# A change to a kernel

A Trainium2 kernel in Tile for eight cores. Each change is traced through the code before it is run; then its result is given, and at the end why.

## The reference

~~~python
import numpy as np
import jax
import jax.numpy as jnp
def _softmax(x, axis=-1):
    return jax.nn.softmax(x, axis=axis)
def _gelu(x):
    return jax.nn.gelu(x, approximate=True)
def _silu(x):
    return jax.nn.silu(x)
def _sigmoid(x):
    return jax.nn.sigmoid(x)
def _layernorm(x, axis=-1, eps=1e-05):
    m = jnp.mean(x, axis=axis, keepdims=True)
    v = jnp.var(x, axis=axis, keepdims=True)
    return (x - m) / jnp.sqrt(v + eps)
def _scatter_add(tgt, idx, src, axis=0):
    return tgt.at[idx].add(src)
def _segment_sum(src, seg, n):
    return jax.ops.segment_sum(src, seg, n)
kernel_name = 'mk_adj_resnorm_d1_adj_r2_1f7e69'
def setup_float32(seed: int=0):
    np.random.seed(seed)
    _w = jnp.asarray
    def _rec_inputs():
        import jax
        import jax.numpy as jnp
        _gk = jax.random.key(0)
        x = -0.0001071 + 1.001 * jax.random.normal(jax.random.fold_in(_gk, 1), (8, 1500, 64), jnp.float32)
        _w = (1.0 + jnp.arange(1500, dtype=jnp.float32)) ** (-0.5)
        _w = _w / _w.mean()
        _pij = jnp.clip(0.0106667 * _w[:, None] * _w[None, :], 0.0, 1.0)
        _a = jax.random.uniform(jax.random.fold_in(_gk, 2), (8, 1500, 1500)) < _pij
        _af = _a.astype(jnp.float32)
        adj = _af
        return (x, adj)
    x, adj = _rec_inputs()
    def _L0_gnn_setup():
        import jax, jax.numpy as jnp
        import numpy as np
        B, N, F = (2, 1500, 64)
        H, OUT, ATT = (4, 16, 16)
        DENSITY = 0.01
        key = jax.random.key(0)
        ks = jax.random.split(key, 6)
        h = jax.random.normal(ks[0], (B, N, F), dtype=jnp.float32)
        a = (jax.random.uniform(ks[1], (B, N, N)) < DENSITY).astype(jnp.float32)
        glorot = lambda k, shape: jax.random.uniform(k, shape, jnp.float32, -1.0, 1.0) * jnp.sqrt(6.0 / (shape[-2] + shape[-1]))
        kernel = glorot(ks[2], (H, F, OUT))
        attention_kernel = glorot(ks[3], (H, F, ATT))
        attention_kernel_2 = glorot(ks[4], (H, F, ATT))
        bias = jax.random.normal(ks[5], (1, 1, H, OUT), dtype=jnp.float32) * 0.01
        return {'h': h, 'a': a, 'kernel': kernel, 'attention_kernel': attention_kernel, 'attention_kernel_2': attention_kernel_2, 'bias': bias}
    _L0_gnn_all = _L0_gnn_setup()
    _L0_gnn_in = {k: v for k, v in _L0_gnn_all.items() if k in ('kernel', 'attention_kernel', 'attention_kernel_2', 'bias')}
    del _L0_gnn_all
    return {'x': x, 'adj': adj, 'L0_gnn_kernel': _L0_gnn_in['kernel'], 'L0_gnn_attention_kernel': _L0_gnn_in['attention_kernel'], 'L0_gnn_attention_kernel_2': _L0_gnn_in['attention_kernel_2'], 'L0_gnn_bias': _L0_gnn_in['bias']}
def reference_float32(x, adj, L0_gnn_kernel, L0_gnn_attention_kernel, L0_gnn_attention_kernel_2, L0_gnn_bias):
    import jax
    import jax.numpy as jnp
    def _L0_gnn_ref(h, a, kernel, attention_kernel, attention_kernel_2, bias):
        import jax, jax.numpy as jnp
        import numpy as np
        B, N, F = (2, 1500, 64)
        H, OUT, ATT = (4, 16, 16)
        DENSITY = 0.01
        feats = jnp.einsum('bnf,hfo->bhno', h, kernel)
        f_self = jnp.einsum('bnf,hfd->hbnd', h, attention_kernel)
        f_other = jnp.einsum('bnf,hfd->hbdn', h, attention_kernel_2)
        a_h = a[None]
        scores = jnp.einsum('hbnd,hbdm->hbnm', f_self, f_other)
        masked = a_h * scores
        masked = jnp.where(masked >= 0, masked, 0.2 * masked)
        masked = masked / jnp.sqrt(jnp.float32(ATT))
        masked = masked + jnp.where(a_h == 0, jnp.float32(-1000000000.0), jnp.float32(0.0))
        attn = jax.nn.softmax(masked, axis=-1)
        attn = attn * jnp.where(a_h == 0, jnp.float32(0.0), jnp.float32(1.0))
        attn = jnp.transpose(attn, (1, 0, 2, 3))
        node_features = jnp.einsum('bhnm,bhmo->bhno', attn, feats)
        node_features = node_features + jnp.transpose(bias, (0, 2, 1, 3))
        node_features = jax.nn.relu(node_features)
        node_features = jnp.transpose(node_features, (0, 2, 1, 3))
        return node_features.reshape(-1, N, H * OUT)
    x = _layernorm(x + _L0_gnn_ref(x, adj, L0_gnn_kernel, L0_gnn_attention_kernel, L0_gnn_attention_kernel_2, L0_gnn_bias), axis=-1)
    return x
_drawn_inputs = setup_float32
def setup_float32(seed=0):
    import zlib
    import numpy as np
    out = dict(_drawn_inputs(seed))
    spreads = {}
    factors = {'L0_gnn_bias': 7.56}
    for name, (base, spread) in spreads.items():
        noise = np.random.default_rng([zlib.crc32(name.encode()), seed]).standard_normal(out[name].shape)
        drawn = base * np.exp(spread * noise) if base else spread * noise
        out[name] = jnp.asarray(drawn.astype(out[name].dtype))
    for name, factor in factors.items():
        out[name] = (out[name] * factor).astype(out[name].dtype)
    return out
def setup_inputs():
    return {k: jnp.asarray(v).astype(jnp.bfloat16) for k, v in setup_float32(0).items()}
def reference(**inputs):
    out = reference_float32(**{k: v.astype(jnp.float32) for k, v in inputs.items()})
    return jax.tree.map(lambda v: v.astype(jnp.bfloat16), out)
~~~

## The kernel

This version passes the check below.

~~~python
import concourse.bass as bass
import concourse.tile as tile
from concourse import mybir
F32 = mybir.dt.float32
BF16 = mybir.dt.bfloat16
ACTF = mybir.ActivationFunctionType
OP = mybir.AluOpType
AX = mybir.AxisListType
ET = mybir.EngineType
N = 1500
NT = 12
CH = [(0, 512), (512, 512), (1024, 476)]
MS = [min(128 * t, N - 128) for t in range(NT)]
PSC = 2.0 ** -11
ESC = 0.2 / PSC
def input_shard_spec():
    b = ("core_a", "core_b", "hbm")
    return {"x": (b, None, None), "adj": (b, None, None)}
def _units():
    pats = {
        0: [2, 2, "ft0", 2, 2, "fo1", 2, 2, "ft1", 2, 2, "fo2", 2, 2, "ft2", 2, 2, 2, "fs1", 2, 2, 2, "fs2",
            2, 2, 2, 1, 2, 2, 2, 1, 2],
        1: [2, 2, 1, 2, 2, 2, 1, 2, 2, 2, "T0", 2, 2, 2, 1, 2, 2, 2, 1, 2, 2, 2, 1, 2, 2, 2, 1, 2],
        2: [2, 2, 1, 2, 2, 2, 1, 2, 2, 2, "T1", 2, 2, 2, 1, 2, 2, 2, 1, 2, 2, 2, 1, 2, 2, 2, 1, 2],
    }
    units = []
    for c in range(3):
        heads = [(t, h) for t in range(NT) for h in (0, 2, 1, 3)]
        for it in pats[c]:
            if isinstance(it, int):
                take, heads = heads[:it], heads[it:]
                if take:
                    units.append(("H", c, take))
            elif it[0] == "T":
                units.append(("T", int(it[1])))
            else:
                units.append(("P", it[:2], int(it[2])))
        while heads:
            take, heads = heads[:2], heads[2:]
            units.append(("H", c, take))
    return units
def kernel(tc, ins, outs):
    nc = tc.nc
    x, adj = ins["x"], ins["adj"]
    kern, k1, k2, bias = (ins["L0_gnn_kernel"], ins["L0_gnn_attention_kernel"],
                          ins["L0_gnn_attention_kernel_2"], ins["L0_gnn_bias"])
    out = outs[0]
    with (
        tc.sbuf_pool(name="const", bufs=1) as cp,
        tc.sbuf_pool(name="work", bufs=3) as wp,
        tc.sbuf_pool(name="fin", bufs=2) as fp,
        tc.psum_pool(name="z2", bufs=3) as z2p,
        tc.psum_pool(name="z1", bufs=1) as z1p,
        tc.psum_pool(name="ap", bufs=1) as ap_,
        tc.manual_schedule(engines={ET.PE, ET.Activation, ET.DVE}),
    ):
        xn = cp.tile([128, 3, 4, 64], BF16, name="xn")
        ws = cp.tile([65, 4, 32], BF16, name="ws")
        wo = cp.tile([65, 4, 32], BF16, name="wo")
        wf = cp.tile([65, 4, 32], BF16, name="wf")
        nc.vector.memset(ws[:], 0.0)
        nc.vector.memset(wo[:], 0.0)
        nc.vector.memset(wf[:], 0.0)
        nc.sync.dma_start(out=xn[:, 0:2].rearrange("p c j f -> p c (j f)"),
                          in_=x[0, 0:1024, :].rearrange("(c p j) f -> p c (j f)", c=2, j=4))
        nc.sync.dma_start(out=wo[0:64, :, 0:16], in_=k2[:, :, :].rearrange("h f d -> f h d"))
        nc.sync.dma_start(out=ws[0:64, :, 0:16], in_=k1[:, :, :].rearrange("h f d -> f h d"))
        nc.sync.dma_start(out=xn[0:119, 2], in_=x[0, 1024:1500, :].rearrange("(p j) f -> p j f", j=4))
        nc.gpsimd.dma_start(out=wf[0:64, :, 0:16], in_=kern[:, :, :].rearrange("h f d -> f h d"))
        nc.gpsimd.dma_start(out=wf[64:65, :, 0:16], in_=bias[0, :, :, :])
        at = cp.tile([128, NT, 1504], BF16, name="at")
        atx = cp.tile([128, NT, 16], BF16, name="atx")
        first = [(0, 1), (1, 4), (4, 8), (8, 11)]
        rest = [(0, 4), (4, 8), (8, 11)]
        for ci, (n0, n1) in enumerate(((0, 512), (512, 1024), (1024, 1488))):
            for b0, b1 in (first if ci == 0 else rest):
                nc.sync.dma_start_transpose(out=at[:, b0:b1, n0:n1], in_=adj[0, n0:n1, 128 * b0:128 * b1])
            nc.sync.dma_start_transpose(out=at[:, 11:12, n0:n1], in_=adj[0, n0:n1, N - 128:N])
        nc.sync.dma_start_transpose(out=atx[:, 0:11, :], in_=adj[0, N - 16:N, 0:1408])
        nc.sync.dma_start_transpose(out=atx[:, 11:12, :], in_=adj[0, N - 16:N, N - 128:N])
        warm = cp.tile([128, 512], BF16, name="warm")
        nc.vector.memset(warm[:], 0.0)
        idb = cp.tile([128, 128], BF16, name="idb")
        nc.gpsimd.memset(idb[:], 0.0)
        nc.gpsimd.affine_select(out=idb[:], in_=idb[:], compare_op=OP.not_equal, fill=1.0, base=0,
                                pattern=[[-1, 128]], channel_multiplier=1)
        cc4 = cp.tile([128, 4], F32, name="cc4")
        nc.gpsimd.memset(cc4[:], 0.0)
        nc.gpsimd.affine_select(out=cc4[:], in_=cc4[:], compare_op=OP.not_equal, fill=-1.0625, base=-16,
                                pattern=[[-32, 4]], channel_multiplier=1)
        nc.gpsimd.tensor_copy(at[:, :, 1488:1500], atx[:, :, 4:16])
        ccol = cp.tile([128, 1], F32, name="ccol")
        nc.vector.reduce_sum(ccol[:], cc4[:], axis=AX.X)
        mask = [cp.tile([128, 1], F32, name=f"mask{i}") for i in range(2)]
        for i in range(2):
            for q in range(4):
                nc.vector.memset(mask[i][32 * q:32 * q + 32], 1.0 if q % 2 == i else 0.0)
        eshift = cp.tile([128, 1], F32, name="eshift")
        nc.vector.memset(eshift[:], ESC)
        epsc = cp.tile([128, 1], F32, name="epsc")
        nc.vector.memset(epsc[:], 1e-5)
        mhalf = cp.tile([128, 4], F32, name="mhalf")
        nc.vector.memset(mhalf[:], -0.5)
        nc.vector.memset(wo[64:65, :, 16:17], 1.0)
        nc.vector.memset(wf[64:65, :, 16:17], 1.0)
        xT = [cp.tile([65, 512], BF16, name=f"xT{c}") for c in range(3)]
        for c in range(3):
            nc.vector.memset(xT[c][64:65, :], 1.0)
        tb = cp.tile([65, 128], BF16, name="tb")
        fs1 = [cp.tile([128, 512], BF16, name=f"fs1{c}") for c in range(3)]
        fs2 = [cp.tile([128, 512], BF16, name=f"fs2{c}") for c in range(3)]
        fo = [[cp.tile([128, 512], BF16, name=f"fo{i}{c}") for c in range(3)] for i in range(2)]
        ft = [cp.tile([128, 4, 4, 32], BF16, name=f"ft{c}") for c in range(3)]
        res = [cp.tile([128, 4, 64], BF16, name=f"res{c}") for c in range(3)]
        nc.gpsimd.memset(res[2][:], 0.0)
        tl = cp.tile([128, 1], F32, name="tl")
        nc.scalar.activation(tl[:], epsc[:], ACTF.Exp, scale=-1.0)
        def flat(wt_):
            return wt_[:].rearrange("f h d -> f (h d)")
        wz = z2p.tile([128, 2, 512], F32, name="wz", tag="z2")
        def fill(n):
            for i in range(n):
                nc.tensor.matmul(wz[:, i % 2, :], lhsT=warm[:, 0:128], rhs=warm[:], start=True, stop=True)
        fill(6)
        pta = z1p.tile([64, 2, 128], BF16, name="pta", tag="z1")
        ptb = z2p.tile([64, 2, 128], BF16, name="ptb", tag="z2")
        pt12 = ap_.tile([64, 2, 4, 128], BF16, name="pt12", tag="agg")
        def trx(c, pt, js):
            w4 = CH[c][1] // 4
            for i, j in enumerate(js):
                nc.tensor.transpose(pt[:, i, 0:w4], xn[0:w4, c, j, :], idb[0:w4, 0:w4])
        def evx(eng, c, pt, js):
            w4 = CH[c][1] // 4
            o = xT[c][0:64, 0:4 * w4].rearrange("f (p j) -> f j p", j=4)[:, js[0]:js[-1] + 1]
            eng(o, pt[:, 0:len(js), 0:w4])
        def proj(dst, w_, c):
            w = CH[c][1]
            nc.tensor.matmul(dst[:, 0:w], lhsT=flat(w_), rhs=xT[c][:, 0:w], start=True, stop=True)
        def mkfs2(c):
            w = CH[c][1]
            nc.gpsimd.tensor_scalar(fs2[c][:, 0:w], fs1[c][:, 0:w], 0.25, ccol[:], OP.mult, OP.add)
        trx(0, pta, (0, 1))
        trx(0, ptb, (2, 3))
        trx(1, pt12[:, 0], range(4))
        evx(nc.vector.tensor_copy, 0, pta, (0, 1))
        evx(nc.scalar.copy, 0, ptb, (2, 3))
        pp0 = z2p.tile([128, 512], F32, name="pp0", tag="z2")
        pp1 = z1p.tile([128, 512], F32, name="pp1", tag="z1")
        proj(pp0, ws, 0)
        proj(pp1, wo, 0)
        trx(2, pt12[:, 1], range(4))
        nc.scalar.mul(fs1[0][:], pp0[:], PSC)
        nc.vector.tensor_scalar_mul(fo[0][0][:, 0:128], pp1[:, 0:128], mask[0][:])
        nc.vector.tensor_scalar_mul(fo[1][0][:, 0:128], pp1[:, 0:128], mask[1][:])
        mkfs2(0)
        def late0():
            nc.scalar.activation(fo[0][0][:, 128:512], pp1[:, 128:512], ACTF.Copy, scale=mask[0][:])
            nc.scalar.activation(fo[1][0][:, 128:512], pp1[:, 128:512], ACTF.Copy, scale=mask[1][:])
            evx(nc.scalar.copy, 1, pt12[:, 0], range(4))
            nc.vector.tensor_scalar_mul(tb[64:65, :], wf[64:65].rearrange("f h d -> f (h d)"), 1e-30)
        units = _units()
        U = len(units)
        s1 = [k for k, u in enumerate(units) if u[0] == "H" and len(u[2]) == 1]
        onact = set(s1[:-1])
        st = [dict() for _ in units]
        agg = [None] * 3
        asb = [None] * 3
        pending = []
        def mslice(t):
            if t < 11:
                return t // 4, 128 * (t % 4)
            return 2, MS[11] - 1024
        def emit_S(k):
            u = units[k]
            if u[0] == "H":
                _, c, hs = u
                w = CH[c][1]
                z = (z2p if len(hs) == 2 else z1p).tile([128, len(hs), 512], F32, name="z", tag=f"z{len(hs)}")
                st[k]["z"] = z
                for i, (t, h) in list(enumerate(hs)) * (3 if 1 < k < 14 else 2 if 1 < k < 28 else 1):
                    fc, o = mslice(t)
                    nc.tensor.matmul(z[:, i, 0:w], lhsT=fo[h % 2][fc][64 * (h // 2):64 * (h // 2) + 64, o:o + 128],
                                     rhs=fs1[c][64 * (h // 2):64 * (h // 2) + 64, 0:w], start=True, stop=True)
            elif u[0] == "P":
                z = z1p.tile([128, 512], F32, name="pz", tag="z1")
                st[k]["z"] = z
                if u[1] == "ft":
                    g = u[2]
                    for q in range(4):
                        fc, o = mslice(4 * g + q)
                        nc.tensor.matmul(z[:, 128 * q:128 * q + 128], lhsT=xT[fc][:, o:o + 128], rhs=flat(wf),
                                         start=True, stop=True)
                else:
                    proj(z, wo if u[1] == "fo" else ws, u[2])
            else:
                c = u[1]
                T = z1p.tile([128, 4, 4, 32], BF16, name="T", tag="z1")
                st[k]["z"] = T
                transT(c, T)
        def amask(k):
            _, c, hs = units[k]
            n0, w = CH[c]
            t0, t1 = hs[0][0], hs[-1][0]
            a = at[:, t0:t1 + 1, n0:n0 + w]
            if len(hs) == 2 and t0 == t1:
                a = a.broadcast_to((128, 2, w))
            return a
        def emit_relu(k):
            _, c, hs = units[k]
            w = CH[c][1]
            z = st[k]["z"]
            if k in onact:
                nc.scalar.activation(z[:, :, 0:w], z[:, :, 0:w], ACTF.Relu)
            else:
                nc.vector.scalar_tensor_tensor(z[:, :, 0:w], z[:, :, 0:w], 0.0, amask(k), OP.max, OP.add)
        def emit_S2(k):
            _, c, hs = units[k]
            w = CH[c][1]
            z = st[k]["z"]
            for i, (t, h) in enumerate(hs):
                fc, o = mslice(t)
                nc.tensor.matmul(z[:, i, 0:w], lhsT=fo[h % 2][fc][64 * (h // 2):64 * (h // 2) + 64, o:o + 128],
                                 rhs=fs2[c][64 * (h // 2):64 * (h // 2) + 64, 0:w], start=False, stop=True, skip_group_check=True)
        def emit_exp(k):
            _, c, hs = units[k]
            w = CH[c][1]
            z = st[k]["z"]
            L = len(hs)
            wt = wp.tile([128, L, 512], BF16, name="wt", tag=f"wt{L}", bufs=12 if L == 2 else 5)
            if k in onact:
                w0 = wp.tile([128, L, 512], BF16, name="w0", tag="w0", bufs=2)
                nc.scalar.activation(w0[:, :, 0:w], z[:, :, 0:w], ACTF.Exp, scale=ESC, bias=eshift[:])
                nc.gpsimd.tensor_tensor(wt[:, :, 0:w], w0[:, :, 0:w], amask(k), OP.mult)
            else:
                nc.scalar.activation(wt[:, :, 0:w], z[:, :, 0:w], ACTF.Exp, scale=ESC)
            st[k]["wt"] = wt
            for i, (t, h) in enumerate(hs):
                pending.append((k, c, t, h, wt[:, i, 0:w]))
        def emit_G(item):
            k, c, t, h, wv = item
            w = CH[c][1]
            if agg[c] is None:
                agg[c] = ap_.tile([128, 512], F32, name="agg", tag="agg")
                nc.tensor.matmul(agg[c][:, 0:w], lhsT=tb[64:65, :], rhs=xT[c][64:65, 0:w], start=True, stop=False,
                                 skip_group_check=True)
            if t == 11:
                lhsT = ft[2][:, 3, h, :]
            else:
                lhsT = ft[t // 4][:, t % 4, h, :]
            nc.tensor.matmul(agg[c][32 * h:32 * h + 32, 0:w], lhsT=lhsT, rhs=wv, start=False,
                             stop=(t == NT - 1), skip_group_check=True)
        def emit_asb(c):
            w = CH[c][1]
            asb[c] = fp.tile([128, 512], BF16, name="asb")
            nc.vector.tensor_copy(asb[c][:, 0:w], agg[c][:, 0:w])
        def transT(c, T):
            n0, w = CH[c]
            for j in range(4):
                nc.tensor.transpose(T[0:w // 4, j].rearrange("p h d -> p (h d)"),
                                    asb[c][:, 0:w].rearrange("q (p j) -> q j p", j=4)[:, j, :], idb[:])
        fin = {}
        def fin_start(c, T):
            P = CH[c][1] // 4
            f = fin[c] = dict(T=T, P=P)
            f["rc"] = fp.tile([128, 16, 1], F32, name="rc")
            f["y"] = fp.tile([128, 4, 64], F32, name="y")
            f["bs"] = fp.tile([128, 4, 6], F32, name="bs")
            f["mv"] = fp.tile([128, 4, 2], F32, name="mv")
            f["rs"] = fp.tile([128, 4], F32, name="rs")
        def fin_rc(c):
            f = fin[c]
            P = f["P"]
            f["Tm"] = f["T"][0:P].rearrange("p j h d -> p (j h) d")
            nc.vector.reciprocal(f["rc"][0:P], f["Tm"][:, :, 16:17])
        def fin_y(c, eng):
            f = fin[c]
            P, y = f["P"], f["y"]
            yv = y[0:P].rearrange("p j (h d) -> p (j h) d", h=4)
            nc.vector.scalar_tensor_tensor(yv, f["Tm"][:, :, 0:16], 0.0, f["rc"][0:P].broadcast_to((P, 16, 16)),
                                           OP.max, OP.mult)
            eng.tensor_tensor(y[0:P], y[0:P], xn[0:P, c], OP.add)
        def fin_stats(c):
            f = fin[c]
            P = f["P"]
            for j in range(4):
                nc.vector.bn_stats(f["bs"][0:P, j], f["y"][0:P, j])
            for j in range(4):
                nc.vector.bn_aggr(f["mv"][0:P, j], f["bs"][0:P, j])
        def fin_out(c, eng):
            f = fin[c]
            P, y, mv, rs = f["P"], f["y"], f["mv"], f["rs"]
            if c < 2:
                nc.gpsimd.tensor_tensor(rs[0:P], mv[0:P, :, 1], epsc[0:P].broadcast_to((P, 4)), OP.add)
                nc.gpsimd.tensor_tensor(rs[0:P], rs[0:P], mhalf[0:P], OP.pow)
            else:
                nc.scalar.activation(rs[0:P], mv[0:P, :, 1], ACTF.Sqrt, bias=epsc[0:P])
            eng.tensor_tensor(y[0:P], y[0:P], mv[0:P, :, 0:1].broadcast_to((P, 4, 64)), OP.subtract)
            if c == 2:
                nc.vector.reciprocal(rs[0:P], rs[0:P])
            eng.tensor_tensor(res[c][0:P], y[0:P], rs[0:P].rearrange("p (j o) -> p j o", o=1).broadcast_to((P, 4, 64)),
                              OP.mult)
        every = [cp.tile([128, 8, 256], BF16, name=f"every{c}") for c in range(3)]
        def exchange(c):
            n0, w = CH[c]
            with tc.collective(replica_groups=[list(range(8))], shared_outs=[every[c][:]], sems=1) as cc:
                (recv,) = cc.sems
                inc = cc.remote_dma_broadcast_einops(every[c][:], res[c][:].rearrange("p j d -> p (j d)"),
                                                     remote_sem=recv, repeat="R p f -> S p R f")
                cc.wait_inc(recv, inc, acquire=[every[c][:]])
            nc.sync.dma_start(out=out[:, n0:n0 + w, :].rearrange("b (p j) d -> p b (j d)", j=4),
                              in_=every[c][0:w // 4])
        last = {c: max(k for k, u in enumerate(units) if u[0] == "H" and u[1] == c) for c in range(3)}
        flushed = -1
        stage = {}
        heldS = []
        def is_z1(k):
            return units[k][0] != "H" or len(units[k][2]) == 1
        def is_act(k):
            return 0 <= k < U and k in onact
        emit_S(0)
        emit_S(1)
        emit_S(2)
        late0()
        for k in range(U + 6):
            kind = units[k][0] if k < U else None
            if kind == "H" and k not in onact:
                emit_relu(k)
            if k in stage:
                stage[k]()
            for c in range(3):
                if flushed >= c and asb[c] is None:
                    if k >= last[c] + 4:
                        emit_asb(c)
            if kind == "H":
                if not is_act(k):
                    emit_S2(k)
                    emit_exp(k)
            elif kind == "P":
                _, what, c = units[k]
                z = st[k]["z"]
                if what == "ft":
                    nc.scalar.copy(ft[c][:].rearrange("p t h d -> p (t h d)"), z[:])
                    if c == 0:
                        evx(nc.vector.tensor_copy, 2, pt12[:, 1], range(4))
                    if c == 2:
                        nc.gpsimd.memset(ft[2][0:36, 3], 0.0)
                else:
                    w = CH[c][1]
                    if what == "fo":
                        nc.scalar.activation(fo[0][c][:, 0:w], z[:, 0:w], ACTF.Copy, scale=mask[0][:])
                        nc.scalar.activation(fo[1][c][:, 0:w], z[:, 0:w], ACTF.Copy, scale=mask[1][:])
                    else:
                        nc.scalar.mul(fs1[c][:, 0:w], z[:, 0:w], PSC)
                        mkfs2(c)
            elif kind == "T":
                c = units[k][1]
                fin_start(c, st[k]["z"])
                fin_rc(c)
                stage[k + 1] = lambda c=c: fin_y(c, nc.gpsimd)
                stage[k + 3] = lambda c=c: fin_stats(c)
                stage[k + 4] = lambda c=c: (fin_out(c, nc.gpsimd), exchange(c))
            if is_act(k + 1):
                emit_relu(k + 1)
            while heldS:
                emit_S(heldS.pop())
            if is_act(k - 1):
                emit_S2(k - 1)
                emit_exp(k - 1)
            if k == last[2]:
                nc.scalar.activation(tl[:], eshift[:], ACTF.Sqrt)
            if k + 3 < U and not is_z1(k + 3):
                if is_act(k):
                    heldS.append(k + 3)
                else:
                    emit_S(k + 3)
            if 2 < k + 2 < U and is_z1(k + 2):
                emit_S(k + 2)
            def ready(it):
                lag = 3 if it[0] in onact else 2
                c = it[1]
                return it[0] + lag <= k and (c == 0 or asb[c - 1] is not None)
            if k + 1 >= U or is_z1(k + 1) or any(last[c] + 3 <= k <= last[c] + 4 for c in range(3)):
                while pending and ready(pending[0]):
                    c = pending[0][1]
                    emit_G(pending.pop(0))
                    if not any(it[1] == c for it in pending) and k >= last[c] + 2:
                        flushed = c
        if asb[2] is None:
            emit_asb(2)
        T = z1p.tile([128, 4, 4, 32], BF16, name="T", tag="z1")
        transT(2, T)
        fin_start(2, T)
        fin_rc(2)
        fin_y(2, nc.vector)
        fin_stats(2)
        fin_out(2, nc.vector)
        exchange(2)
~~~

## The check

Each version is built for the chip and then run in the instruction-level simulator with its race detector on. The run must end, and the outputs must be finite and agree with the reference within bounds. A version can fail by a data race, a semaphore race, a deadlock, NaN or inf, wrong values, a read of memory that it has not written, or a refusal by the build. The simulator fills memory that was never written with NaN and refuses most reads of bytes that still belong to an earlier tile. Tile gives a tile its slot at its first write; tiles of one tag take their slots in the order in which the code first writes them, while other ready work may be reordered; a deadlock over slots is found when the kernel is built.

## Change 1, to the kernel above

~~~diff
--- before.py
+++ after.py
@@ -9,7 +9,9 @@
 ET = mybir.EngineType
 N = 1500
 NT = 12
-CH = [(0, 512), (512, 512), (1024, 476)]
+CH = [(0, 464, 4), (464, 464, 4), (928, 444, 4), (1372, 128, 1)]
+NC_ = len(CH)
+MCH = [(0, 512), (512, 512), (1024, 476)]
 MS = [min(128 * t, N - 128) for t in range(NT)]
 PSC = 2.0 ** -11
 ESC = 0.2 / PSC
@@ -18,26 +20,25 @@
     return {"x": (b, None, None), "adj": (b, None, None)}
 def _units():
     pats = {
-        0: [2, 2, "ft0", 2, 2, "fo1", 2, 2, "ft1", 2, 2, "fo2", 2, 2, "ft2", 2, 2, 2, "fs1", 2, 2, 2, "fs2",
-            2, 2, 2, 1, 2, 2, 2, 1, 2],
-        1: [2, 2, 1, 2, 2, 2, 1, 2, 2, 2, "T0", 2, 2, 2, 1, 2, 2, 2, 1, 2, 2, 2, 1, 2, 2, 2, 1, 2],
-        2: [2, 2, 1, 2, 2, 2, 1, 2, 2, 2, "T1", 2, 2, 2, 1, 2, 2, 2, 1, 2, 2, 2, 1, 2, 2, 2, 1, 2],
+        0: [2, 2, "ft0", 2, 2, "fo1", 2, 2, "ft1", 2, 2, "x3", 2, 2, "fo2", 2, 2, "ft2", 2, 2, "fs1", 2, 2, 2, "fs2",
+            2, 2, 2, "fs3", 2, 2, 2, 2],
+        1: [1, 2, 2, 2, 1, 2, 2, 2, "T0", 2, 2, 2, 1, 2, 2, 2, 1, 2, 2, 2, 1, 2, 2, 2, 1, 2, 2, 2],
+        2: [1, 2, 2, 2, 1, 2, 2, 2, "T1", 2, 2, 2, 1, 2, 2, 2, 1, 2, 2, 2, 1, 2, 2, 2, 1, 2, 2, 2],
+        3: [8, 8, 8, 8, "T2", 8, 8],
     }
     units = []
-    for c in range(3):
+    for c in range(NC_):
         heads = [(t, h) for t in range(NT) for h in (0, 2, 1, 3)]
         for it in pats[c]:
             if isinstance(it, int):
                 take, heads = heads[:it], heads[it:]
-                if take:
-                    units.append(("H", c, take))
+                assert len(take) == it, (c, it)
+                units.append(("H", c, take))
             elif it[0] == "T":
                 units.append(("T", int(it[1])))
             else:
-                units.append(("P", it[:2], int(it[2])))
-        while heads:
-            take, heads = heads[:2], heads[2:]
-            units.append(("H", c, take))
+                units.append(("P", it[:-1], int(it[-1])))
+        assert not heads, (c, len(heads))
     return units
 def kernel(tc, ins, outs):
     nc = tc.nc
@@ -54,25 +55,28 @@
         tc.psum_pool(name="ap", bufs=1) as ap_,
         tc.manual_schedule(engines={ET.PE, ET.Activation, ET.DVE}),
     ):
-        xn = cp.tile([128, 3, 4, 64], BF16, name="xn")
+        xa = cp.tile([128, 3, 4, 64], BF16, name="xa")
+        x3 = cp.tile([128, 1, 64], BF16, name="x3")
+        xn = [xa[:, 0], xa[:, 1], xa[:, 2], x3[:]]
         ws = cp.tile([65, 4, 32], BF16, name="ws")
         wo = cp.tile([65, 4, 32], BF16, name="wo")
         wf = cp.tile([65, 4, 32], BF16, name="wf")
         nc.vector.memset(ws[:], 0.0)
         nc.vector.memset(wo[:], 0.0)
         nc.vector.memset(wf[:], 0.0)
-        nc.sync.dma_start(out=xn[:, 0:2].rearrange("p c j f -> p c (j f)"),
-                          in_=x[0, 0:1024, :].rearrange("(c p j) f -> p c (j f)", c=2, j=4))
+        nc.sync.dma_start(out=xa[0:116, 0:2].rearrange("p c j f -> p c (j f)"),
+                          in_=x[0, 0:928, :].rearrange("(c p j) f -> p c (j f)", c=2, j=4))
         nc.sync.dma_start(out=wo[0:64, :, 0:16], in_=k2[:, :, :].rearrange("h f d -> f h d"))
         nc.sync.dma_start(out=ws[0:64, :, 0:16], in_=k1[:, :, :].rearrange("h f d -> f h d"))
-        nc.sync.dma_start(out=xn[0:119, 2], in_=x[0, 1024:1500, :].rearrange("(p j) f -> p j f", j=4))
+        nc.sync.dma_start(out=xa[0:111, 2], in_=x[0, 928:1372, :].rearrange("(p j) f -> p j f", j=4))
+        nc.gpsimd.dma_start(out=x3[:, 0], in_=x[0, 1372:1500, :])
         nc.gpsimd.dma_start(out=wf[0:64, :, 0:16], in_=kern[:, :, :].rearrange("h f d -> f h d"))
         nc.gpsimd.dma_start(out=wf[64:65, :, 0:16], in_=bias[0, :, :, :])
         at = cp.tile([128, NT, 1504], BF16, name="at")
         atx = cp.tile([128, NT, 16], BF16, name="atx")
         first = [(0, 1), (1, 4), (4, 8), (8, 11)]
         rest = [(0, 4), (4, 8), (8, 11)]
-        for ci, (n0, n1) in enumerate(((0, 512), (512, 1024), (1024, 1488))):
+        for ci, (n0, n1) in enumerate(((0, 464), (464, 928), (928, 1376), (1376, 1488))):
             for b0, b1 in (first if ci == 0 else rest):
                 nc.sync.dma_start_transpose(out=at[:, b0:b1, n0:n1], in_=adj[0, n0:n1, 128 * b0:128 * b1])
             nc.sync.dma_start_transpose(out=at[:, 11:12, n0:n1], in_=adj[0, n0:n1, N - 128:N])
@@ -103,16 +107,18 @@
         nc.vector.memset(mhalf[:], -0.5)
         nc.vector.memset(wo[64:65, :, 16:17], 1.0)
         nc.vector.memset(wf[64:65, :, 16:17], 1.0)
-        xT = [cp.tile([65, 512], BF16, name=f"xT{c}") for c in range(3)]
-        for c in range(3):
-            nc.vector.memset(xT[c][64:65, :], 1.0)
+        xT = cp.tile([65, N], BF16, name="xT")
+        for n0, w in ((0, 464), (464, 560), (1024, 476)):
+            nc.vector.memset(xT[64:65, n0:n0 + w], 1.0)
         tb = cp.tile([65, 128], BF16, name="tb")
-        fs1 = [cp.tile([128, 512], BF16, name=f"fs1{c}") for c in range(3)]
-        fs2 = [cp.tile([128, 512], BF16, name=f"fs2{c}") for c in range(3)]
+        fs1 = [cp.tile([128, 512], BF16, name=f"fs1{c}") for c in range(NC_)]
+        fs2 = [cp.tile([128, 512], BF16, name=f"fs2{c}") for c in range(NC_)]
         fo = [[cp.tile([128, 512], BF16, name=f"fo{i}{c}") for c in range(3)] for i in range(2)]
         ft = [cp.tile([128, 4, 4, 32], BF16, name=f"ft{c}") for c in range(3)]
-        res = [cp.tile([128, 4, 64], BF16, name=f"res{c}") for c in range(3)]
-        nc.gpsimd.memset(res[2][:], 0.0)
+        res = [cp.tile([128, CH[c][2], 64], BF16, name=f"res{c}") for c in range(NC_)]
+        for c in range(3):
+            nc.gpsimd.memset(res[c][96:128], 0.0)
+        fox = [cp.tile([128, 512], BF16, name=f"fox{c}") for c in range(3)]
         tl = cp.tile([128, 1], F32, name="tl")
         nc.scalar.activation(tl[:], epsc[:], ACTF.Exp, scale=-1.0)
         def flat(wt_):
@@ -126,16 +132,15 @@
         ptb = z2p.tile([64, 2, 128], BF16, name="ptb", tag="z2")
         pt12 = ap_.tile([64, 2, 4, 128], BF16, name="pt12", tag="agg")
         def trx(c, pt, js):
-            w4 = CH[c][1] // 4
+            P = CH[c][1] // CH[c][2]
             for i, j in enumerate(js):
-                nc.tensor.transpose(pt[:, i, 0:w4], xn[0:w4, c, j, :], idb[0:w4, 0:w4])
+                nc.tensor.transpose(pt[:, i, 0:P], xn[c][0:P, j, :], idb[0:P, 0:P])
         def evx(eng, c, pt, js):
-            w4 = CH[c][1] // 4
-            o = xT[c][0:64, 0:4 * w4].rearrange("f (p j) -> f j p", j=4)[:, js[0]:js[-1] + 1]
-            eng(o, pt[:, 0:len(js), 0:w4])
-        def proj(dst, w_, c):
-            w = CH[c][1]
-            nc.tensor.matmul(dst[:, 0:w], lhsT=flat(w_), rhs=xT[c][:, 0:w], start=True, stop=True)
+            n0, w, J = CH[c]
+            o = xT[0:64, n0:n0 + w].rearrange("f (p j) -> f j p", j=J)[:, js[0]:js[-1] + 1]
+            eng(o, pt[:, 0:len(js), 0:w // J])
+        def proj(dst, w_, n0, w):
+            nc.tensor.matmul(dst[:, 0:w], lhsT=flat(w_), rhs=xT[:, n0:n0 + w], start=True, stop=True)
         def mkfs2(c):
             w = CH[c][1]
             nc.gpsimd.tensor_scalar(fs2[c][:, 0:w], fs1[c][:, 0:w], 0.25, ccol[:], OP.mult, OP.add)
@@ -146,60 +151,76 @@
         evx(nc.scalar.copy, 0, ptb, (2, 3))
         pp0 = z2p.tile([128, 512], F32, name="pp0", tag="z2")
         pp1 = z1p.tile([128, 512], F32, name="pp1", tag="z1")
-        proj(pp0, ws, 0)
-        proj(pp1, wo, 0)
+        proj(pp0, ws, 0, 464)
+        proj(pp1, wo, 0, 384)
         trx(2, pt12[:, 1], range(4))
-        nc.scalar.mul(fs1[0][:], pp0[:], PSC)
+        nc.scalar.mul(fs1[0][:, 0:464], pp0[:, 0:464], PSC)
         nc.vector.tensor_scalar_mul(fo[0][0][:, 0:128], pp1[:, 0:128], mask[0][:])
         nc.vector.tensor_scalar_mul(fo[1][0][:, 0:128], pp1[:, 0:128], mask[1][:])
         mkfs2(0)
         def late0():
+            evx(nc.scalar.copy, 1, pt12[:, 0], range(4))
+            proj(pp1[:, 384:512], wo, 384, 128)
             nc.scalar.activation(fo[0][0][:, 128:512], pp1[:, 128:512], ACTF.Copy, scale=mask[0][:])
             nc.scalar.activation(fo[1][0][:, 128:512], pp1[:, 128:512], ACTF.Copy, scale=mask[1][:])
-            evx(nc.scalar.copy, 1, pt12[:, 0], range(4))
             nc.vector.tensor_scalar_mul(tb[64:65, :], wf[64:65].rearrange("f h d -> f (h d)"), 1e-30)
         units = _units()
         U = len(units)
         s1 = [k for k, u in enumerate(units) if u[0] == "H" and len(u[2]) == 1]
-        onact = set(s1[:-1])
+        onact = set(s1)
         st = [dict() for _ in units]
-        agg = [None] * 3
-        asb = [None] * 3
+        agg = [None] * NC_
+        asb = [None] * NC_
         pending = []
         def mslice(t):
             if t < 11:
                 return t // 4, 128 * (t % 4)
             return 2, MS[11] - 1024
+        def slots(hs):
+            if len(hs) < 8:
+                return list(enumerate(hs))
+            t0 = hs[0][0]
+            return [(2 * h + t - t0, (t, h)) for t, h in hs]
+        def zt(L):
+            if L == 8:
+                return z2p.tile([128, 8, 128], F32, name="z", tag="z2")
+            return (z2p if L == 2 else z1p).tile([128, L, 512], F32, name="z", tag=f"z{L}")
         def emit_S(k):
             u = units[k]
             if u[0] == "H":
                 _, c, hs = u
                 w = CH[c][1]
-                z = (z2p if len(hs) == 2 else z1p).tile([128, len(hs), 512], F32, name="z", tag=f"z{len(hs)}")
+                z = zt(len(hs))
                 st[k]["z"] = z
-                for i, (t, h) in list(enumerate(hs)) * (3 if 1 < k < 14 else 2 if 1 < k < 28 else 1):
+                for i, (t, h) in slots(hs) * (3 if 1 < k < 6 else 2 if 1 < k < 12 else 1):
                     fc, o = mslice(t)
                     nc.tensor.matmul(z[:, i, 0:w], lhsT=fo[h % 2][fc][64 * (h // 2):64 * (h // 2) + 64, o:o + 128],
                                      rhs=fs1[c][64 * (h // 2):64 * (h // 2) + 64, 0:w], start=True, stop=True)
             elif u[0] == "P":
-                z = z1p.tile([128, 512], F32, name="pz", tag="z1")
-                st[k]["z"] = z
+                if u[1] != "x":
+                    z = z1p.tile([128, 512], F32, name="pz", tag="z1")
+                    st[k]["z"] = z
                 if u[1] == "ft":
                     g = u[2]
                     for q in range(4):
-                        fc, o = mslice(4 * g + q)
-                        nc.tensor.matmul(z[:, 128 * q:128 * q + 128], lhsT=xT[fc][:, o:o + 128], rhs=flat(wf),
+                        m0 = MS[4 * g + q]
+                        nc.tensor.matmul(z[:, 128 * q:128 * q + 128], lhsT=xT[:, m0:m0 + 128], rhs=flat(wf),
                                          start=True, stop=True)
+                elif u[1] == "x":
+                    z = st[k]["z"] = z1p.tile([64, 1, 128], BF16, name="pt3", tag="z1")
+                    trx(3, z, (0,))
+                elif u[1] == "fo":
+                    proj(z, wo, *MCH[u[2]])
                 else:
-                    proj(z, wo if u[1] == "fo" else ws, u[2])
+                    proj(z, ws, *CH[u[2]][:2])
             else:
                 c = u[1]
-                T = z1p.tile([128, 4, 4, 32], BF16, name="T", tag="z1")
+                T = z1p.tile([128, CH[c][2], 4, 32], BF16, name="T", tag="z1")
                 st[k]["z"] = T
                 transT(c, T)
         def amask(k):
             _, c, hs = units[k]
-            n0, w = CH[c]
+            n0, w, _ = CH[c]
             t0, t1 = hs[0][0], hs[-1][0]
             a = at[:, t0:t1 + 1, n0:n0 + w]
             if len(hs) == 2 and t0 == t1:
@@ -212,12 +233,20 @@
             if k in onact:
                 nc.scalar.activation(z[:, :, 0:w], z[:, :, 0:w], ACTF.Relu)
             else:
-                nc.vector.scalar_tensor_tensor(z[:, :, 0:w], z[:, :, 0:w], 0.0, amask(k), OP.max, OP.add)
+                L = len(hs)
+                if L == 8:
+                    zb = z[:].rearrange("p (h t) n -> p t h n", t=2)
+                    parts = [(zb[:, i], at[:, hs[0][0] + i:hs[0][0] + i + 1, CH[c][0]:CH[c][0] + w]
+                              .broadcast_to((128, 4, w))) for i in range(2)]
+                else:
+                    parts = [(z[:, :, 0:w], amask(k))]
+                for zv, am in parts:
+                    nc.vector.scalar_tensor_tensor(zv, zv, 0.0, am, OP.max, OP.add)
         def emit_S2(k):
             _, c, hs = units[k]
             w = CH[c][1]
             z = st[k]["z"]
-            for i, (t, h) in enumerate(hs):
+            for i, (t, h) in slots(hs):
                 fc, o = mslice(t)
                 nc.tensor.matmul(z[:, i, 0:w], lhsT=fo[h % 2][fc][64 * (h // 2):64 * (h // 2) + 64, o:o + 128],
                                  rhs=fs2[c][64 * (h // 2):64 * (h // 2) + 64, 0:w], start=False, stop=True, skip_group_check=True)
@@ -226,7 +255,7 @@
             w = CH[c][1]
             z = st[k]["z"]
             L = len(hs)
-            wt = wp.tile([128, L, 512], BF16, name="wt", tag=f"wt{L}", bufs=12 if L == 2 else 5)
+            wt = wp.tile([128, L, w if L == 8 else 512], BF16, name="wt", tag=f"wt{L}", bufs={1: 5, 2: 12, 8: 6}[L])
             if k in onact:
                 w0 = wp.tile([128, L, 512], BF16, name="w0", tag="w0", bufs=2)
                 nc.scalar.activation(w0[:, :, 0:w], z[:, :, 0:w], ACTF.Exp, scale=ESC, bias=eshift[:])
@@ -234,14 +263,14 @@
             else:
                 nc.scalar.activation(wt[:, :, 0:w], z[:, :, 0:w], ACTF.Exp, scale=ESC)
             st[k]["wt"] = wt
-            for i, (t, h) in enumerate(hs):
+            for i, (t, h) in slots(hs):
                 pending.append((k, c, t, h, wt[:, i, 0:w]))
         def emit_G(item):
             k, c, t, h, wv = item
             w = CH[c][1]
             if agg[c] is None:
                 agg[c] = ap_.tile([128, 512], F32, name="agg", tag="agg")
-                nc.tensor.matmul(agg[c][:, 0:w], lhsT=tb[64:65, :], rhs=xT[c][64:65, 0:w], start=True, stop=False,
+                nc.tensor.matmul(agg[c][:, 0:w], lhsT=tb[64:65, :], rhs=xT[64:65, CH[c][0]:CH[c][0] + w], start=True, stop=False,
                                  skip_group_check=True)
             if t == 11:
                 lhsT = ft[2][:, 3, h, :]
@@ -252,21 +281,21 @@
         def emit_asb(c):
             w = CH[c][1]
             asb[c] = fp.tile([128, 512], BF16, name="asb")
-            nc.vector.tensor_copy(asb[c][:, 0:w], agg[c][:, 0:w])
+            (nc.vector.tensor_copy if c == 3 else nc.scalar.copy)(asb[c][:, 0:w], agg[c][:, 0:w])
         def transT(c, T):
-            n0, w = CH[c]
-            for j in range(4):
-                nc.tensor.transpose(T[0:w // 4, j].rearrange("p h d -> p (h d)"),
-                                    asb[c][:, 0:w].rearrange("q (p j) -> q j p", j=4)[:, j, :], idb[:])
+            n0, w, J = CH[c]
+            for j in range(J):
+                nc.tensor.transpose(T[0:w // J, j].rearrange("p h d -> p (h d)"),
+                                    asb[c][:, 0:w].rearrange("q (p j) -> q j p", j=J)[:, j, :], idb[:])
         fin = {}
         def fin_start(c, T):
-            P = CH[c][1] // 4
-            f = fin[c] = dict(T=T, P=P)
-            f["rc"] = fp.tile([128, 16, 1], F32, name="rc")
-            f["y"] = fp.tile([128, 4, 64], F32, name="y")
-            f["bs"] = fp.tile([128, 4, 6], F32, name="bs")
-            f["mv"] = fp.tile([128, 4, 2], F32, name="mv")
-            f["rs"] = fp.tile([128, 4], F32, name="rs")
+            P, J = CH[c][1] // CH[c][2], CH[c][2]
+            f = fin[c] = dict(T=T, P=P, J=J)
+            f["rc"] = fp.tile([128, 4 * J, 1], F32, name="rc")
+            f["y"] = fp.tile([128, J, 64], F32, name="y")
+            f["bs"] = fp.tile([128, J, 6], F32, name="bs")
+            f["mv"] = fp.tile([128, J, 2], F32, name="mv")
+            f["rs"] = fp.tile([128, J], F32, name="rs")
         def fin_rc(c):
             f = fin[c]
             P = f["P"]
@@ -274,42 +303,42 @@
             nc.vector.reciprocal(f["rc"][0:P], f["Tm"][:, :, 16:17])
         def fin_y(c, eng):
             f = fin[c]
-            P, y = f["P"], f["y"]
+            P, y, J = f["P"], f["y"], f["J"]
             yv = y[0:P].rearrange("p j (h d) -> p (j h) d", h=4)
-            nc.vector.scalar_tensor_tensor(yv, f["Tm"][:, :, 0:16], 0.0, f["rc"][0:P].broadcast_to((P, 16, 16)),
+            nc.vector.scalar_tensor_tensor(yv, f["Tm"][:, :, 0:16], 0.0, f["rc"][0:P].broadcast_to((P, 4 * J, 16)),
                                            OP.max, OP.mult)
-            eng.tensor_tensor(y[0:P], y[0:P], xn[0:P, c], OP.add)
+            eng.tensor_tensor(y[0:P], y[0:P], xn[c][0:P], OP.add)
         def fin_stats(c):
             f = fin[c]
             P = f["P"]
-            for j in range(4):
+            for j in range(f["J"]):
                 nc.vector.bn_stats(f["bs"][0:P, j], f["y"][0:P, j])
-            for j in range(4):
+            for j in range(f["J"]):
                 nc.vector.bn_aggr(f["mv"][0:P, j], f["bs"][0:P, j])
         def fin_out(c, eng):
             f = fin[c]
-            P, y, mv, rs = f["P"], f["y"], f["mv"], f["rs"]
-            if c < 2:
-                nc.gpsimd.tensor_tensor(rs[0:P], mv[0:P, :, 1], epsc[0:P].broadcast_to((P, 4)), OP.add)
+            P, y, mv, rs, J = f["P"], f["y"], f["mv"], f["rs"], f["J"]
+            if c < 3:
+                nc.gpsimd.tensor_tensor(rs[0:P], mv[0:P, :, 1], epsc[0:P].broadcast_to((P, J)), OP.add)
                 nc.gpsimd.tensor_tensor(rs[0:P], rs[0:P], mhalf[0:P], OP.pow)
+                eng.tensor_tensor(y[0:P], y[0:P], mv[0:P, :, 0:1].broadcast_to((P, J, 64)), OP.subtract)
+                eng.tensor_tensor(res[c][0:P], y[0:P],
+                                  rs[0:P].rearrange("p (j o) -> p j o", o=1).broadcast_to((P, J, 64)), OP.mult)
             else:
                 nc.scalar.activation(rs[0:P], mv[0:P, :, 1], ACTF.Sqrt, bias=epsc[0:P])
-            eng.tensor_tensor(y[0:P], y[0:P], mv[0:P, :, 0:1].broadcast_to((P, 4, 64)), OP.subtract)
-            if c == 2:
                 nc.vector.reciprocal(rs[0:P], rs[0:P])
-            eng.tensor_tensor(res[c][0:P], y[0:P], rs[0:P].rearrange("p (j o) -> p j o", o=1).broadcast_to((P, 4, 64)),
-                              OP.mult)
-        every = [cp.tile([128, 8, 256], BF16, name=f"every{c}") for c in range(3)]
+                nc.vector.tensor_scalar(res[c][0:P, 0], y[0:P, 0], mv[0:P, 0, 0:1], rs[0:P], OP.subtract, OP.mult)
+        every = [cp.tile([128, 8, 64 * CH[c][2]], BF16, name=f"every{c}") for c in range(NC_)]
         def exchange(c):
-            n0, w = CH[c]
+            n0, w, J = CH[c]
             with tc.collective(replica_groups=[list(range(8))], shared_outs=[every[c][:]], sems=1) as cc:
                 (recv,) = cc.sems
                 inc = cc.remote_dma_broadcast_einops(every[c][:], res[c][:].rearrange("p j d -> p (j d)"),
                                                      remote_sem=recv, repeat="R p f -> S p R f")
                 cc.wait_inc(recv, inc, acquire=[every[c][:]])
-            nc.sync.dma_start(out=out[:, n0:n0 + w, :].rearrange("b (p j) d -> p b (j d)", j=4),
-                              in_=every[c][0:w // 4])
-        last = {c: max(k for k, u in enumerate(units) if u[0] == "H" and u[1] == c) for c in range(3)}
+            nc.sync.dma_start(out=out[:, n0:n0 + w, :].rearrange("b (p j) d -> p b (j d)", j=J),
+                              in_=every[c][0:w // J])
+        last = {c: max(k for k, u in enumerate(units) if u[0] == "H" and u[1] == c) for c in range(NC_)}
         flushed = -1
         stage = {}
         heldS = []
@@ -319,18 +348,14 @@
             return 0 <= k < U and k in onact
         emit_S(0)
         emit_S(1)
+        late0()
         emit_S(2)
-        late0()
         for k in range(U + 6):
             kind = units[k][0] if k < U else None
             if kind == "H" and k not in onact:
                 emit_relu(k)
             if k in stage:
                 stage[k]()
-            for c in range(3):
-                if flushed >= c and asb[c] is None:
-                    if k >= last[c] + 4:
-                        emit_asb(c)
             if kind == "H":
                 if not is_act(k):
                     emit_S2(k)
@@ -338,18 +363,22 @@
             elif kind == "P":
                 _, what, c = units[k]
                 z = st[k]["z"]
-                if what == "ft":
+                if what == "x":
+                    evx(nc.scalar.copy, 3, z, (0,))
+                elif what == "ft":
                     nc.scalar.copy(ft[c][:].rearrange("p t h d -> p (t h d)"), z[:])
                     if c == 0:
                         evx(nc.vector.tensor_copy, 2, pt12[:, 1], range(4))
                     if c == 2:
                         nc.gpsimd.memset(ft[2][0:36, 3], 0.0)
                 else:
-                    w = CH[c][1]
                     if what == "fo":
-                        nc.scalar.activation(fo[0][c][:, 0:w], z[:, 0:w], ACTF.Copy, scale=mask[0][:])
-                        nc.scalar.activation(fo[1][c][:, 0:w], z[:, 0:w], ACTF.Copy, scale=mask[1][:])
+                        w = MCH[c][1]
+                        nc.scalar.copy(fox[c][:, 0:w], z[:, 0:w])
+                        for i in range(2):
+                            nc.gpsimd.tensor_scalar(fo[i][c][:, 0:w], fox[c][:, 0:w], mask[i][:], None, OP.mult)
                     else:
+                        w = CH[c][1]
                         nc.scalar.mul(fs1[c][:, 0:w], z[:, 0:w], PSC)
                         mkfs2(c)
             elif kind == "T":
@@ -366,7 +395,10 @@
             if is_act(k - 1):
                 emit_S2(k - 1)
                 emit_exp(k - 1)
-            if k == last[2]:
+            for c in range(NC_):
+                if flushed >= c and asb[c] is None and k >= last[c] + 3:
+                    emit_asb(c)
+            if k == last[3]:
                 nc.scalar.activation(tl[:], eshift[:], ACTF.Sqrt)
             if k + 3 < U and not is_z1(k + 3):
                 if is_act(k):
@@ -379,19 +411,19 @@
                 lag = 3 if it[0] in onact else 2
                 c = it[1]
                 return it[0] + lag <= k and (c == 0 or asb[c - 1] is not None)
-            if k + 1 >= U or is_z1(k + 1) or any(last[c] + 3 <= k <= last[c] + 4 for c in range(3)):
+            if k + 1 >= U or is_z1(k + 1) or any(last[c] + 2 <= k <= last[c] + 3 for c in range(NC_)):
                 while pending and ready(pending[0]):
                     c = pending[0][1]
                     emit_G(pending.pop(0))
                     if not any(it[1] == c for it in pending) and k >= last[c] + 2:
                         flushed = c
-        if asb[2] is None:
-            emit_asb(2)
-        T = z1p.tile([128, 4, 4, 32], BF16, name="T", tag="z1")
-        transT(2, T)
-        fin_start(2, T)
-        fin_rc(2)
-        fin_y(2, nc.vector)
-        fin_stats(2)
-        fin_out(2, nc.vector)
-        exchange(2)
+        if asb[3] is None:
+            emit_asb(3)
+        T = z1p.tile([128, 1, 4, 32], BF16, name="T", tag="z1")
+        transT(3, T)
+        fin_start(3, T)
+        fin_rc(3)
+        fin_y(3, nc.vector)
+        fin_stats(3)
+        fin_out(3, nc.vector)
+        exchange(3)
~~~

### Trace

1. The diff, in order.
- `CH` becomes four chunks with a stride count J: (0,464,4), (464,464,4), (928,444,4), (1372,128,1). `MCH` keeps the old 512 split for `fo`.
- `_units`: new patterns, units `x3` and `fs3`, and units of 8 heads for chunk 3. Asserts replace the filler loop.
- `xn` becomes views of `xa` and `x3`; the loads and adjacency transposes follow the new bounds.
- `xT` is one [65,1500] tile. `fs1`, `fs2`, `res` and `every` get four members, and `fox` is new.
- Prologue: `proj(pp1, wo, 0, 384)`, with the remaining 128 columns in `late0`, now ahead of `emit_S(2)`.
- `slots` and `zt`: a [128,8,128] F32 tile under tag z2. `emit_S`, `emit_relu`, `emit_S2` and `emit_exp` use it; `wt8` has 6 buffers.
- `emit_asb` moves to ScalarE except for chunk 3, and runs later in the trip. `onact` includes every single. `fo` goes through `fox` and GpSimd. The tail handles chunk 3.

2. Unit counts. Chunk 0 has pairs 2+2+2+2+2+2+2+3+3+4 = 24, so 48 heads. Chunks 1 and 2 each have 6 singles and 21 pairs, so 48. Chunk 3 has 6×8 = 48. `"x3"[:-1]` is `x` and `"ft0"[:-1]` is `ft`. The asserts hold.

3. Are all bytes of `xT` written before they are read? Chunk 0 (0..463) is evacuated in the prologue. `proj(pp1, wo, 0, 384)` and `proj(pp0, ws, 0, 464)` stay inside it. `late0` first evacuates chunk 1 (to 927), then projects 384..511. `emit_S(2)` is ft0, reads 0..511 and follows `late0`. Chunk 2 (928..1371) is evacuated at k=2. fo1 is unit 5, emitted at k=3, and reads 512..1023, already present. x3 is unit 11, emitted at k=9 and evacuated at k=11. fo2 is unit 14, emitted at k=12. ft2 (unit 17) and fs3 come later. The ones row is set in three pieces: 0..463, 464..1023, 1024..1499. Closed.

4. Is `fo` ready for its users? The t=4 pair is the ninth, unit 12, emitted at k=9, while fo1 is evacuated at k=5. The t=8 pair is the seventeenth, unit 23, emitted at k=20, while fo2 is evacuated at k=14. GpSimd reads `fox` and mask in SBUF, never PSUM. Legal.

5. Is the second projection into `pp1` harmful? It starts with `start=True` in the same bank. The Trainium skill's PSUM page says such a matmul clears bits but leaves the other data in place. Columns 0..383 are only read afterwards and never accumulated onto. Harmless.

6. Odd transpose: `trx(2, ...)` writes 111 bf16 columns in rows of 128. The zeroed half word is column 111, which `evx` never reads. Adjacency row counts 464, 464, 448 and 112 are multiples of 16, and `atx` supplies 1488..1499. Partitions 96..127 of `res[0..2]` are cleared before the result writes, and `res[3]` is filled fully. Closed.

7. PSUM space: z2 3×2 banks, z1 1, agg 1, so 8. The [128,8,128] F32 tile is 4096 bytes, again 2 banks. It fits.

8. Flush order: let L = `last[2]`. Its final pair is ready at k=L+2, where the condition `last[c] + 2 <= k` holds, so `flushed=2`. `emit_asb(2)` runs at L+3. T2 is unit L+5 and is emitted later in that same trip L+3. Chunk 3's items are held until then, when at most three `wt8` tiles of 6 are live. No slot cycle appears. pt12 is last read at k=2 and agg is first written at k=4.

9. Do different row tiles share a bank in the 8-head units? For t0=0 the order of hs is (0,0),(0,2),(0,1),(0,3),(1,0),(1,2),(1,1),(1,3). `[(2 * h + t - t0, (t, h)) for t, h in hs]` gives slots 0,4,2,6,1,5,3,7. Each slot is 128 F32 = 512 bytes, so slots 0..3 fill one bank and 4..7 the other. Heads 0 and 1 use rows 0..63 and write the first bank; heads 2 and 3 use rows 64..127 and write the second. No row-tile collision.

10. Do the written-bits survive until `emit_S2`? `emit_S` issues every matmul with `start=True`. First bank: slot 0 clears the bank and sets its own columns; slot 2 clears the whole bank again, slot 0's bits included; slot 1 does likewise; slot 3 is last. The PSUM page states that the zero region is the entire 2 KiB bank on the quadrants written, and here all four quadrants are written. After `emit_S`, only columns of slot 3 have bits set, and in the second bank only slot 7. The data of the others is intact, so the relu reads correct scores.

11. `emit_relu` then writes max(z,0)+a into all eight slots on VectorE. By the same page that changes no bits. `emit_S2` issues `start=False` in slot order 0,4,2,6,1,5,3,7. Slot 0's bits are clear, so the matmul overwrites max(z,0)+a; slots 4, 2, 6, 1 and 5 do likewise. Only slots 3 and 7 add. In the older pair and single units each head owns a full bank, so their bits stay set. `skip_group_check=True` turns off the group check at this place.

12. Consequence with numbers. `fs2` is 0.25·fs1 plus −1.0625 in row 16 of each group, where `fo` holds 1. An overwritten slot holds about −1.0625 + 0.25·s, with s scaled by 2^-11. `Exp` with scale 409.6 gives about exp(−435), which is 0. A proper neighbour gives 1−1.0625 = −0.0625, about exp(−25.6), a usable weight. So six of eight head slots contribute zero. Heads 0 and 2 get nothing for any t; heads 1 and 3 get only odd t.

13. Is the result NaN? `agg[3]` starts from `tb` with 1e-30 in the denominator and 1e-30·bias in the numerator, so the reciprocal is finite and heads 0 and 2 give relu(bias). Rows 1372..1499 are then layernorm(x + mostly bias) in place of attention sums over roughly eight neighbours with features of order one. The error is a sizeable fraction of one on 128 of 1500 rows in every batch.

14. Weighing. Ordering, space, slots and first writes close in steps 3 to 9. The lost accumulation of steps 10 and 11 is certain on every schedule, since PE writes land in issue order. No error is raised for it, and the values stay finite. The forecast is wrong values in the last chunk's rows.

Verdict before the run: it gives wrong values (chance of passing: 5 in 100).

### Result

The version gave wrong values.

~~~text
AssertionError: relative error 1.335693e-01 > 2e-2
assert 0.13356932739929817 < 0.02
~~~

## Trying a fix

Steps 10 and 11 found this fault: relative error 1.335693e-01 against 2e-2 fits `start=True` on every matmul of an 8-head `emit_S`, which leaves bits only for slots 3 and 7. A repair can let each bank be cleared once, by slots 0 and 4, so `emit_S2` adds in all eight slots.

~~~diff
--- before.py
+++ after.py
@@ -196,5 +196,6 @@
                     fc, o = mslice(t)
                     nc.tensor.matmul(z[:, i, 0:w], lhsT=fo[h % 2][fc][64 * (h // 2):64 * (h // 2) + 64, o:o + 128],
-                                     rhs=fs1[c][64 * (h // 2):64 * (h // 2) + 64, 0:w], start=True, stop=True)
+                                     rhs=fs1[c][64 * (h // 2):64 * (h // 2) + 64, 0:w],
+                                     start=(len(hs) < 8 or i % 4 == 0), stop=True, skip_group_check=(len(hs) == 8))
             elif u[0] == "P":
                 if u[1] != "x":
~~~

Slots come in the order 0, 4, 2, 6, 1, 5, 3, 7, so slots 0 and 4 open their banks. The other six find clear bits, overwrite and set their own, and `emit_S2` then adds everywhere. Disjoint columns and one row tile per bank keep this sound, and the repeats touch no 8-head unit. The risk is that `start=False` on a tile's unwritten columns counts as a read and is refused. Space and order are unchanged. Chance of passing: 87 in 100.

The patched version passed the check.

The pass confirms that opening each bank once, at slots 0 and 4, restores the accumulation in the 8-head units, and that the forecast's risk of a refused `start=False` did not occur. The patch cures the fault and adds no ordering. It keeps the packing of four heads to a bank and gives up nothing of the change. The pass is the simulator's: the patched version was not run on a chip.

## Why change 1 failed

The rule is from the Trainium skill's PSUM page: a matmul with `start=True` clears the written-bits of its whole 2 KiB bank on the quadrants it writes and leaves the data, and VectorE writes change no bits. Before the change, `[128, len(hs), 512]` gave each head a bank of its own. A chip would give wrong sums too, by the same page, with no error raised (not run).

The trace in hindsight. Step 10 decided it, and step 11 carried it to the second matmul. One phrase of step 13 is false: the rows are not `x` plus "mostly bias", since by step 12 heads 1 and 3, half of the columns, still sum over their neighbours in odd t. Step 11's remark that `skip_group_check=True` "turns off the group check" is an inference from the argument's name. Step 13's size of the error was an estimate; the message confirms values beyond the bound but names no rows. The patched version leaves the projection of step 5, the flush order of step 8 and the bank layout of step 9 unchanged, so its pass supports their closing in the simulator.

To carry over. When several accumulating outputs are packed into one PSUM bank, list the matmuls in issue order and mark whose written-bits each `start=True` clears before a later `start=False` pass relies on them.
